# A change to a kernel

A Trainium2 kernel in Tile for eight cores. Each change is traced through the code before it is run; then its result is given, and at the end why.

## The inputs

From the reference program:

~~~python
kernel_name = 'mk_seq_preln_d1_jaxref_r4_9ed6d1'
_drawn_inputs = setup_float32
def setup_float32(seed: int=0):
    np.random.seed(seed)
    _w = jnp.asarray
    def _L0_attn_setup():
        import jax, jax.numpy as jnp
        import numpy as np
        DIM = 256
        HEADS = 16
        DIM_HEAD = 64
        DIM_INNER = HEADS * DIM_HEAD
        def rms_norm(x, gamma):
            eps = 1e-12
            norm = jnp.maximum(jnp.linalg.norm(x, axis=-1, keepdims=True), eps)
            return x / norm * x.shape[-1] ** 0.5 * (gamma + 1.0)
        key = jax.random.key(0)
        k1, k2, k3 = jax.random.split(key, 3)
        x = jax.random.normal(k1, (2, 512, DIM), dtype=jnp.float32)
        gamma = jnp.zeros((DIM,), dtype=jnp.float32)
        w_qkv = jax.random.normal(k2, (DIM, DIM_INNER * 3), dtype=jnp.float32) * DIM ** (-0.5)
        w_out = jax.random.normal(k3, (DIM_INNER, DIM), dtype=jnp.float32) * DIM_INNER ** (-0.5)
        return {'x': x, 'gamma': gamma, 'w_qkv': w_qkv, 'w_out': w_out}
    _L0_attn_in = _L0_attn_setup()
    def _L0_ffn_setup():
        import jax, jax.numpy as jnp
        import numpy as np
        NUM_EXPERTS = 8
        TOP_K = 2
        key = jax.random.key(0)
        ks = jax.random.split(key, 4)
        B, S, H, F = (4, 1024, 256, 1024)
        x = jax.random.normal(ks[0], (B, S, H), dtype=jnp.float32)
        router_w = jax.random.normal(ks[1], (H, NUM_EXPERTS), dtype=jnp.float32) * 0.02
        w1 = jax.random.normal(ks[2], (H, F), dtype=jnp.float32) * 0.02
        b1 = jnp.zeros((F,), dtype=jnp.float32)
        w2 = jax.random.normal(ks[3], (F, H), dtype=jnp.float32) * 0.02
        b2 = jnp.zeros((H,), dtype=jnp.float32)
        return {'x': x, 'router_w': router_w, 'w1': w1, 'b1': b1, 'w2': w2, 'b2': b2}
    _L0_ffn_in = _L0_ffn_setup()
    _d = {'L0_attn_x': _L0_attn_in['x'], 'L0_attn_gamma': _L0_attn_in['gamma'], 'L0_attn_w_qkv': _L0_attn_in['w_qkv'], 'L0_attn_w_out': _L0_attn_in['w_out'], 'L0_ffn_router_w': _L0_ffn_in['router_w'], 'L0_ffn_w1': _L0_ffn_in['w1'], 'L0_ffn_b1': _L0_ffn_in['b1'], 'L0_ffn_w2': _L0_ffn_in['w2'], 'L0_ffn_b2': _L0_ffn_in['b2']}
    _x0 = _d['L0_attn_x']
    _d['L0_attn_x'] = jax.random.normal(jax.random.fold_in(jax.random.key(0), 1), (8, 512, 256), dtype=_x0.dtype)
    del _x0
    return _d
def setup_float32(seed=0):
    import zlib
    import numpy as np
    out = dict(_drawn_inputs(seed))
    spreads = {'L0_attn_gamma': (0.0, 0.416), 'L0_ffn_b1': (0.0, 0.1), 'L0_ffn_b2': (0.0, 0.1)}
    factors = {'L0_ffn_router_w': 8.0}
    for name, (base, spread) in spreads.items():
        noise = np.random.default_rng([zlib.crc32(name.encode()), seed]).standard_normal(out[name].shape)
        drawn = base * np.exp(spread * noise) if base else spread * noise
        out[name] = jnp.asarray(drawn.astype(out[name].dtype))
    for name, factor in factors.items():
        out[name] = (out[name] * factor).astype(out[name].dtype)
    return out
def setup_inputs():
    return {k: jnp.asarray(v).astype(jnp.bfloat16) for k, v in setup_float32(0).items()}
~~~

## The kernel

This version passes the check below.

~~~python
import concourse.tile as tile
import concourse.bass as bass
from concourse import mybir
from concourse.masks import make_identity
from concourse.libnrt import PhysicalAddress, logical_to_physical_core_id
from concourse.replica_groups import get_dma_mask_from_physical
F32 = mybir.dt.float32
BF = mybir.dt.bfloat16
AF = mybir.ActivationFunctionType
ALU = mybir.AluOpType
AX = mybir.AxisListType
ET = mybir.EngineType
P = 128
D = 256
NT = 4
NP = 8
GROUPS = ((0, 2), (2, 1), (3, 1))
Z_LO = 1e-20
Z_HI = 1e30
FLAG = P
LN_EPS = 1e-5
RMS_FLOOR = 1e-12
def input_shard_spec():
    return {"L0_attn_x": (("core_a", "core_b", "hbm"), None, None)}
def kernel(tc, ins, outs):
    nc = tc.nc
    x_d = ins["L0_attn_x"]
    gamma_d = ins["L0_attn_gamma"]
    wqkv_d = ins["L0_attn_w_qkv"]
    wo_d = ins["L0_attn_w_out"]
    rw_d = ins["L0_ffn_router_w"]
    w1_d = ins["L0_ffn_w1"]
    b1_d = ins["L0_ffn_b1"]
    w2_d = ins["L0_ffn_w2"]
    b2_d = ins["L0_ffn_b2"]
    out_d = outs[0]
    from contextlib import ExitStack
    with ExitStack() as st:
        cst = st.enter_context(tc.sbuf_pool(name="cst", bufs=1))
        wk = st.enter_context(tc.sbuf_pool(name="wk", bufs=3))
        psS_p = st.enter_context(tc.psum_pool(name="psS", bufs=2))
        psM_p = st.enter_context(tc.psum_pool(name="psM", bufs=2))
        psX_p = st.enter_context(tc.psum_pool(name="psX", bufs=2))
        x = cst.tile([P, NT, D], BF, name="x")
        xv = x_d[0].rearrange("(p t) d -> p t d", p=P)
        nc.sync.dma_start(out=x[:, 0:2, :], in_=xv[:, 0:2, :])
        nc.sync.dma_start(out=x[:, 2:4, :], in_=xv[:, 2:4, :])
        wqkv = cst.tile([P, 2, 3 * 1024], BF, name="wqkv")
        wv3 = wqkv_d[:, :].rearrange("(k p) n -> p k n", p=P)
        gam = cst.tile([P, 2], BF, name="gam")
        for c0 in (0, 1024, 2048, 512, 1536, 2560):
            nc.sync.dma_start(out=wqkv[:, :, c0 : c0 + 512], in_=wv3[:, :, c0 : c0 + 512])
            if c0 == 0:
                nc.sync.dma_start(out=gam[:], in_=gamma_d[:].rearrange("(k p) -> p k", p=P))
        wo = cst.tile([P, NP, D], BF, name="wo")
        nc.sync.dma_start(out=wo[:], in_=wo_d[:, :].rearrange("(c p) n -> p c n", p=P))
        rw = cst.tile([P, 2, 8], BF, name="rw")
        nc.sync.dma_start(out=rw[:], in_=rw_d[:, :].rearrange("(k p) n -> p k n", p=P))
        b1 = cst.tile([P, 8], BF, name="b1")
        nc.sync.dma_start(out=b1[:], in_=b1_d[:].rearrange("(c p) -> p c", p=P))
        b2 = cst.tile([P, D], BF, name="b2")
        nc.sync.dma_start(out=b2[:], in_=b2_d[:].partition_broadcast(P))
        w1 = cst.tile([P, 2, 1024], BF, name="w1")
        nc.sync.dma_start(out=w1[:], in_=w1_d[:, :].rearrange("(k p) n -> p k n", p=P))
        w2 = cst.tile([P, 8, D], BF, name="w2")
        nc.sync.dma_start(out=w2[:], in_=w2_d[:, :].rearrange("(c p) n -> p c n", p=P))
        warm = cst.tile([P, 512], BF, name="warm")
        nc.vector.memset(warm[:], 0.5)
        ident = cst.tile([P, P], BF, name="ident")
        make_identity(nc, ident[:])
        half = cst.tile([P, 8], F32, name="half")
        nc.gpsimd.memset(half[:], -0.5)
        mone = cst.tile([P, 8], F32, name="mone")
        nc.gpsimd.memset(mone[:], -1.0)
        ebase = cst.tile([P, 8], F32, name="ebase")
        nc.gpsimd.memset(ebase[:], 2.718281828459045)
        ones = cst.tile([P, 1], BF, name="ones")
        nc.gpsimd.memset(ones[:], 1.0)
        V = cst.tile([P, NT, 16, 65], BF, name="V")
        nc.gpsimd.memset(V[:, :, :, 64:65], 1.0)
        scr = cst.tile([P, 8], F32, name="scr")
        nc.scalar.activation(scr[:, 0:1], warm[:, 0:1], AF.Sqrt)
        wps = psS_p.tile([P, 2, 512], F32, name="psS")
        for i in range(13):
            nc.tensor.matmul(wps[:, i % 2, :], lhsT=warm[:, 0:P], rhs=warm[:], start=True, stop=True)
        mv = cst.tile([P, NT, 2], F32, name="mv")
        bs4 = cst.tile([P, NT, 6], F32, name="bs4")
        for t in range(NT):
            nc.vector.bn_stats(bs4[:, t, :], x[:, t, :])
        for t in range(NT):
            nc.vector.bn_aggr(mv[:, t, :], bs4[:, t, :])
        ve = cst.tile([P, 2, NT], F32, name="ve")
        nc.vector.tensor_scalar(out=ve[:, 0, :], in0=mv[:, :, 1], scalar1=1e-36, scalar2=None, op0=ALU.max)
        nc.vector.tensor_scalar(out=ve[:, 1, :], in0=mv[:, :, 1], scalar1=LN_EPS, scalar2=None, op0=ALU.add)
        sq = cst.tile([P, 2, NT], F32, name="sq")
        nc.scalar.activation(sq[:], ve[:], AF.Sqrt)
        nc.scalar.activation(scr[:, 1:2], sq[:, 0, 0:1], AF.Exp, scale=-1.0)
        pw = cst.tile([P, 2, NT], F32, name="pw")
        nc.vector.reciprocal(pw[:], sq[:])
        sc = cst.tile([P, NT], F32, name="sc")
        nc.vector.scalar_tensor_tensor(out=sc[:], in0=pw[:, 1, :], scalar=16.0 / RMS_FLOOR, in1=pw[:, 0, :], op0=ALU.mult, op1=ALU.min)
        g1 = cst.tile([P, 2], F32, name="g1")
        nc.gpsimd.tensor_scalar(out=g1[:], in0=gam[:], scalar1=1.0, scalar2=None, op0=ALU.add)
        xn = cst.tile([P, NT, D], BF, name="xn")
        xnT = cst.tile([P, 2, 2, 256], BF, name="xnT")
        for t in range(NT):
            nc.vector.tensor_scalar(out=xn[:, t, :], in0=x[:, t, :], scalar1=mv[:, t, 0:1], scalar2=sc[:, t : t + 1], op0=ALU.subtract, op1=ALU.mult)
        for hf in range(2):
            pt = psX_p.tile([P, 2, 2, P], BF, name="psX")
            for t in range(2):
                for k in range(2):
                    nc.tensor.transpose(pt[:, k, t, :], xn[:, 2 * hf + t, k * P : (k + 1) * P], ident[:])
            nc.vector.tensor_scalar(out=xnT[:, 0, hf, :], in0=pt[:, 0, :, :].rearrange("p t n -> p (t n)"), scalar1=g1[:, 0:1], scalar2=None, op0=ALU.mult)
            nc.scalar.activation(xnT[:, 1, hf, :], pt[:, 1, :, :].rearrange("p t n -> p (t n)"), AF.Copy, scale=g1[:, 1:2])
        qT = [cst.tile([P, 512], BF, name=f"qT{i}") for i in range(NP)]
        kT = [cst.tile([P, 512], BF, name=f"kT{i}") for i in range(NP)]
        attnT = cst.tile([P, NP, 512], BF, name="attnT")
        R = cst.tile([P, 2, NP, 4], F32, name="R")
        x1 = cst.tile([P, NT, D], F32, name="x1")
        x1g = cst.tile([P, NT, D], F32, name="x1g")
        xq = cst.tile([P, NT, D], BF, name="xq")
        x2T = cst.tile([P, 2, 512], BF, name="x2T")
        hT = cst.tile([P, 8, 512], BF, name="hT")
        gate = cst.tile([P, NT], F32, name="gate")
        flag = cst.tile([1, 1], mybir.dt.int32, name="flag")
        y = [cst.tile([P, n * D], BF, name=f"y{g}") for g, (_, n) in enumerate(GROUPS)]
        def xT(k):
            return xnT[:, k, :, :].rearrange("p h n -> p (h n)")
        def proj_half(pool, nm, dst, col, hf, act):
            ps = pool.tile([P, 512], F32, name=nm)
            for k in range(2):
                nc.tensor.matmul(ps[:, 0:256], lhsT=wqkv[:, k, col : col + P], rhs=xnT[:, k, hf, :], start=k == 0, stop=k == 1)
            o = dst[:, hf * 256 : hf * 256 + 256]
            if act:
                nc.scalar.copy(o, ps[:, 0:256])
            else:
                nc.vector.tensor_copy(o, ps[:, 0:256])
        def proj(dst, col):
            ps = psM_p.tile([P, 512], F32, name="psM")
            for k in range(2):
                nc.tensor.matmul(ps[:], lhsT=wqkv[:, k, col : col + P], rhs=xT(k), start=k == 0, stop=k == 1)
            nc.vector.tensor_copy(dst[:], ps[:])
        def pqk(i):
            proj(qT[i], i * P)
            proj(kT[i], 1024 + i * P)
        def vproj(t, hf):
            ps = psM_p.tile([P, 512], F32, name="psM")
            for k in range(2):
                nc.tensor.matmul(ps[:], lhsT=xT(k)[:, t * P : (t + 1) * P], rhs=wqkv[:, k, 2048 + 512 * hf : 2560 + 512 * hf], start=k == 0, stop=k == 1)
            nc.vector.tensor_copy(V[:, t, 8 * hf : 8 * hf + 8, 0:64], ps[:].rearrange("p (h d) -> p h d", h=8))
        PT = {}
        def s_group(i, hf):
            pt = PT[i, hf] = wk.tile([P, 2, 2, 2, 256], BF, name="PT", bufs=7)
            for u in range(2):
                ps = psS_p.tile([P, 2, 2, 256], F32, name="psS")
                for j in range(2):
                    kt = 2 * u + j
                    for h in range(2):
                        nc.tensor.matmul(ps[:, h, j, :], lhsT=kT[i][64 * h : 64 * h + 64, kt * P : (kt + 1) * P], rhs=qT[i][64 * h : 64 * h + 64, hf * 256 : hf * 256 + 256], start=True, stop=True)
                nc.scalar.activation(pt[:, u, :, :, :], ps[:], AF.Exp, scale=0.125)
        ATT = {}
        def av(i, hf):
            ps = psX_p.tile([P, 512], F32, name="psX")
            for q in range(2):
                for h in range(2):
                    c = (2 * q + h) * 65
                    for kt in range(4):
                        nc.tensor.matmul(ps[:, c : c + 65], lhsT=PT[i, hf][:, kt // 2, h, kt % 2, q * P : (q + 1) * P], rhs=V[:, kt, 2 * i + h, :], start=kt == 0, stop=kt == 3)
            v = ps[:, 0:260].rearrange("p (g e) -> p g e", e=65)
            a = ATT[i, hf] = wk.tile([P, 4, 64], BF, name="att", bufs=5)
            nc.vector.reciprocal(R[:, hf, i, :], v[:, :, 64])
            nc.vector.tensor_tensor(out=a[:], in0=v[:, :, 0:64], in1=R[:, hf, i, :].unsqueeze(2).to_broadcast([P, 4, 64]), op=ALU.mult)
        def tr(i, hf):
            pt = psX_p.tile([P, 2, 256], BF, name="psX")
            for a in range(2):
                for q in range(2):
                    nc.tensor.transpose(pt[:, a, q * P : (q + 1) * P], ATT[i + a, hf][:, 2 * q : 2 * q + 2, :].rearrange("p h d -> p (h d)"), ident[:])
            nc.vector.tensor_copy(attnT[:, i : i + 2, hf * 256 : hf * 256 + 256], pt[:])
        def oproj(q):
            ps = psM_p.tile([P, 512], F32, name="psM")
            for c in range(NP):
                nc.tensor.matmul(ps[:, 0:D], lhsT=attnT[:, c, q * P : (q + 1) * P], rhs=wo[:, c, :], start=c == 0, stop=c == NP - 1)
            nc.vector.tensor_tensor(out=x1[:, q, :], in0=ps[:, 0:D], in1=x[:, q, :], op=ALU.add)
        def ln2(q):
            bs = wk.tile([P, 6], F32, name="bs")
            nc.vector.bn_stats(bs[:], x1[:, q, :])
            mv2 = wk.tile([P, 2], F32, name="mv2")
            nc.vector.bn_aggr(mv2[:], bs[:])
            rs = wk.tile([P, 2], F32, name="rs")
            nc.vector.tensor_scalar(out=rs[:, 0:1], in0=mv2[:, 1:2], scalar1=LN_EPS, scalar2=None, op0=ALU.add)
            nc.gpsimd.tensor_tensor(out=rs[:, 1:2], in0=rs[:, 0:1], in1=half[:, 0:1], op=ALU.pow)
            nc.vector.tensor_scalar(out=xq[:, q, :], in0=x1[:, q, :], scalar1=mv2[:, 0:1], scalar2=rs[:, 1:2], op0=ALU.subtract, op1=ALU.mult)
        def ln2t(q0):
            pt = psX_p.tile([P, 2, 256], BF, name="psX")
            for q in range(2):
                for k in range(2):
                    nc.tensor.transpose(pt[:, k, q * P : (q + 1) * P], xq[:, q0 + q, k * P : (k + 1) * P], ident[:])
            nc.vector.tensor_copy(x2T[:, :, q0 * P : q0 * P + 256], pt[:])
        def router(q0):
            ps = psX_p.tile([P, 512], F32, name="psX")
            for q in range(2):
                for k in range(2):
                    nc.tensor.matmul(ps[:, q * 8 : q * 8 + 8], lhsT=x2T[:, k, (q0 + q) * P : (q0 + q + 1) * P], rhs=rw[:, k, :], start=k == 0, stop=k == 1)
            srt = wk.tile([P, 2, 8], F32, name="srt")
            for q in range(2):
                nc.vector.max(srt[:, q, :], ps[:, q * 8 : q * 8 + 8])
            e = wk.tile([P, 4, 2], F32, name="e")
            nc.gpsimd.tensor_tensor(out=e[:, 0, :], in0=srt[:, :, 1], in1=srt[:, :, 0], op=ALU.subtract)
            nc.gpsimd.tensor_tensor(out=e[:, 1, :], in0=ebase[:, 0:2], in1=e[:, 0, :], op=ALU.pow)
            nc.gpsimd.tensor_scalar(out=e[:, 2, :], in0=e[:, 1, :], scalar1=1.0, scalar2=None, op0=ALU.add)
            nc.gpsimd.tensor_tensor(out=e[:, 3, :], in0=e[:, 2, :], in1=mone[:, 0:2], op=ALU.pow)
            nc.gpsimd.tensor_tensor(out=e[:, 0, :], in0=e[:, 1, :], in1=e[:, 3, :], op=ALU.mult)
            nc.gpsimd.tensor_tensor(out=gate[:, q0 : q0 + 2], in0=e[:, 0, :], in1=e[:, 3, :], op=ALU.add)
        def ffn1(q0, f0, pool, nm, nf):
            n = 2 * P
            ps = pool.tile([P, nf, n], F32, name=nm)
            for j in range(nf):
                for k in range(2):
                    nc.tensor.matmul(ps[:, j, :], lhsT=w1[:, k, (f0 + j) * P : (f0 + j + 1) * P], rhs=x2T[:, k, q0 * P : q0 * P + n], start=k == 0, stop=k == 1)
            for j in range(nf):
                nc.scalar.activation(hT[:, f0 + j, q0 * P : q0 * P + n], ps[:, j, :], AF.Gelu_apprx_tanh, bias=b1[:, f0 + j : f0 + j + 1])
        def gated(q):
            nc.vector.scalar_tensor_tensor(out=x1g[:, q, :], in0=b2[:], scalar=gate[:, q : q + 1], in1=x1[:, q, :], op0=ALU.mult, op1=ALU.add)
        def final(q, ps, yo):
            nc.vector.scalar_tensor_tensor(out=yo, in0=ps[:, 0:D], scalar=gate[:, q : q + 1], in1=x1g[:, q, :], op0=ALU.mult, op1=ALU.add)
        def ffn2_mm(q, f, ps):
            nc.tensor.matmul(ps[:, 0:D], lhsT=hT[:, f, q * P : (q + 1) * P], rhs=w2[:, f, :], start=f == 0, stop=f == 7)
        def ffn2(q, yo):
            ps = psM_p.tile([P, 512], F32, name="psM")
            for f in range(8):
                ffn2_mm(q, f, ps)
            final(q, ps, yo)
        def range_flag():
            ok = cst.tile([P, 4], F32, name="ok")
            okb = cst.tile([P, 1], BF, name="okb")
            r = R[:].rearrange("p a b c -> p (a b c)")
            nc.vector.tensor_reduce(out=ok[:, 0:1], in_=r, axis=AX.X, op=ALU.max)
            nc.vector.tensor_reduce(out=ok[:, 1:2], in_=r, axis=AX.X, op=ALU.min)
            nc.vector.tensor_scalar(out=ok[:, 2:3], in0=ok[:, 0:1], scalar1=1.0 / Z_LO, scalar2=None, op0=ALU.is_le)
            nc.vector.scalar_tensor_tensor(out=okb[:], in0=ok[:, 1:2], scalar=1.0 / Z_HI, in1=ok[:, 2:3], op0=ALU.is_ge, op1=ALU.mult)
            return okb
        def flag_mm(okb):
            ps = psX_p.tile([P, 512], F32, name="psX")
            nc.tensor.matmul(ps[0:1, 0:1], lhsT=okb[:], rhs=ones[:], start=True, stop=True)
            nc.vector.tensor_copy(flag[:], ps[0:1, 0:1])
        def safe_attention():
            for i in range(NP):
                for q in range(NT):
                    a = wk.tile([P, 2, 64], BF, name="satt")
                    for h in range(2):
                        ps = psS_p.tile([P, 2, 512], F32, name="psS")
                        nc.tensor.matmul(ps[:, 0, :], lhsT=qT[i][64 * h : 64 * h + 64, q * P : (q + 1) * P], rhs=kT[i][64 * h : 64 * h + 64, :], start=True, stop=True)
                        m = wk.tile([P, 3], F32, name="sm")
                        nc.vector.tensor_reduce(out=m[:, 0:1], in_=ps[:, 0, :], axis=AX.X, op=ALU.max)
                        nc.vector.tensor_scalar(out=m[:, 1:2], in0=m[:, 0:1], scalar1=-0.125, scalar2=None, op0=ALU.mult)
                        pr = wk.tile([P, 512], BF, name="spr")
                        nc.scalar.activation(pr[:], ps[:, 0, :], AF.Exp, scale=0.125, bias=m[:, 1:2])
                        pt = psX_p.tile([P, 512], BF, name="psX")
                        for kt in range(NT):
                            nc.tensor.transpose(pt[:, kt * P : (kt + 1) * P], pr[:, kt * P : (kt + 1) * P], ident[:])
                        pT = wk.tile([P, 512], BF, name="spT")
                        nc.vector.tensor_copy(pT[:], pt[:])
                        po = psM_p.tile([P, 512], F32, name="psM")
                        for kt in range(NT):
                            nc.tensor.matmul(po[:, 0:65], lhsT=pT[:, kt * P : (kt + 1) * P], rhs=V[:, kt, 2 * i + h, :], start=kt == 0, stop=kt == 3)
                        nc.vector.reciprocal(m[:, 2:3], po[:, 64:65])
                        nc.vector.tensor_scalar(out=a[:, h, :], in0=po[:, 0:64], scalar1=m[:, 2:3], scalar2=None, op0=ALU.mult)
                    pt = psX_p.tile([P, 512], BF, name="psX")
                    nc.tensor.transpose(pt[:, 0:P], a[:].rearrange("p h d -> p (h d)"), ident[:])
                    nc.vector.tensor_copy(attnT[:, i, q * P : (q + 1) * P], pt[:, 0:P])
        A, B = 0, 1
        order = ((0, A), (0, B), (1, A), (2, A), (1, B), (3, A), (4, A), (2, B), (5, A), (6, A), (3, B), (7, A), (4, B), (5, B), (6, B), (7, B))
        fill = {
            0: [(pqk, 1)],
            1: [(vproj, 0, 0), (vproj, 1, 0)],
            2: [(pqk, 2), (vproj, 2, 0), (vproj, 3, 0)],
            3: [(av, 0, A), (pqk, 3), (av, 0, B)],
            4: [(av, 1, A), (vproj, 0, 1), (vproj, 1, 1)],
            5: [(pqk, 4), (av, 2, A)],
            6: [(av, 1, B), (tr, 0, A), (vproj, 2, 1), (vproj, 3, 1)],
            7: [(pqk, 5), (av, 3, A)],
            8: [(pqk, 6), (av, 4, A), (tr, 2, A)],
            9: [(av, 2, B), (tr, 0, B), (av, 5, A)],
            10: [(pqk, 7), (tr, 4, A)],
            11: [(av, 6, A), (av, 3, B)],
            12: [(tr, 2, B), (av, 7, A)],
            13: [(av, 4, B), (tr, 6, A)],
            14: [(oproj, 0), (ln2, 0), (oproj, 1), (ln2, 1)],
            15: [(av, 5, B), (tr, 4, B), (ln2t, 0), (av, 6, B), (router, 0)],
        }
        with tc.manual_schedule(engines={ET.PE}):
            proj_half(psM_p, "psM", qT[0], 0, 0, False)
            proj_half(psM_p, "psM", kT[0], 1024, 0, True)
            proj_half(psX_p, "psX", kT[0], 1024, 1, True)
            proj_half(psX_p, "psX", qT[0], 0, 1, False)
            for g, (i, hf) in enumerate(order):
                s_group(i, hf)
                for f, *a in fill[g]:
                    f(*a)
            ffn1(0, 0, psS_p, "psS", 4)
            av(7, B)
            okb = range_flag()
            ffn1(0, 4, psS_p, "psS", 4)
            tr(6, B)
            flag_mm(okb)
            for q in (2, 3):
                oproj(q)
                ln2(q)
        fv = nc.values_load(flag[0:1, 0:1], engines=[ET.PE, ET.Activation, ET.DVE, ET.Pool], min_val=0, max_val=P)
        with tc.If(fv < FLAG):
            safe_attention()
            for q in range(NT):
                oproj(q)
                ln2(q)
            ln2t(0)
            router(0)
            ffn1(0, 0, psS_p, "psS", 4)
            ffn1(0, 4, psS_p, "psS", 4)
        recv = [cst.tile([P, 8, n * D], BF, name=f"recv{g}") for g, (_, n) in enumerate(GROUPS)]
        od = out_d[:, :, :].rearrange("b (p t) d -> p b (t d)", p=P)
        def exchange(cc, gs, first):
            for arm in tc.SwitchCoreId([ET.Pool, ET.SP], n=512):
                r = arm.logical % 8
                base = arm.logical - r
                if r:
                    dst = logical_to_physical_core_id(base, arm.node_id_4)
                    pa = PhysicalAddress.from_phys(dst, node_id=arm.node_id_4)
                    mask = get_dma_mask_from_physical(arm.pa.phys, dst)
                    for g in gs:
                        cc.remote_dma(recv[g][:, r, :], y[g][:], remote_sem=cc.sems[g], pid=pa.pnc, routing_id=pa.rid, dma_engine_mask=mask)
                else:
                    if first:
                        cc.wait_entry_barrier(synchronizes=[e[:] for e in recv])
                    cnt = 0
                    for q in range(1, 8):
                        s = logical_to_physical_core_id(base + q, arm.node_id_4)
                        cnt += bin(get_dma_mask_from_physical(s, arm.pa.phys)).count("1")
                    for g in gs:
                        q0, n = GROUPS[g]
                        c0, c1 = q0 * D, (q0 + n) * D
                        nc.sync.dma_start(out=od[:, 0, c0:c1], in_=y[g][:])
                        cc.wait_inc(cc.sems[g], cnt, acquire=[recv[g][:]])
                        nc.sync.dma_start(out=od[:, 1:8, c0:c1], in_=recv[g][:, 1:8, :])
        with tc.collective(replica_groups=[list(range(8))], shared_outs=[e[:] for e in recv], sems=len(GROUPS)) as cc:
            with tc.manual_schedule(engines={ET.PE}):
                gated(0)
                gated(1)
                ffn2(0, y[0][:, 0:D])
                ffn2(1, y[0][:, D : 2 * D])
                ln2t(2)
            exchange(cc, (0,), True)
            with tc.manual_schedule(engines={ET.PE}):
                ffn1(2, 0, psM_p, "psM", 2)
                router(2)
                ffn1(2, 2, psM_p, "psM", 2)
                ffn1(2, 4, psS_p, "psS", 2)
                ffn1(2, 6, psS_p, "psS", 2)
                gated(2)
                gated(3)
                pss = [psM_p.tile([P, 512], F32, name="psM") for _ in range(2)]
                for f in range(8):
                    for q in (2, 3):
                        ffn2_mm(q, f, pss[q - 2])
                final(2, pss[0], y[1][:])
                final(3, pss[1], y[2][:])
            exchange(cc, (1, 2), False)
~~~

## The check

Each version is built for the chip and then run in the instruction-level simulator with its race detector on. The run must end, and the outputs must be finite and agree with the reference within bounds. A version can fail by a data race, a semaphore race, a deadlock, NaN or inf, wrong values, a read of memory that it has not written, or a refusal by the build. The simulator fills memory that was never written with NaN and refuses most reads of bytes that still belong to an earlier tile. Tile gives a tile its slot at its first write; tiles of one tag take their slots in the order in which the code first writes them, while other ready work may be reordered; a deadlock over slots is found when the kernel is built. The race detector takes semaphore waits and drains, with what follows from them, as order. Queue order serves between TensorE's matmuls and transposes, except in the row-tile case below; on another engine it does not order a compute instruction's write after an earlier compute instruction's read, whatever the distance. It also counts as data races, when nothing orders them, two engines on one PSUM bank and 32-partition quadrant, reads included; two matmuls from different row tiles of one tiling mode into one bank and quadrant; and two Pool instructions in which different Q7 cores both read or both write the same 16 partitions, the cores being counted from each operand's start partition. A wait on an engine's compute instruction covers its earlier compute instructions. Most reads of SBUF or PSUM bytes last written under another tensor's name are refused, padding included.

## Change 1, to the kernel above

~~~diff
--- before.py
+++ after.py
@@ -76,8 +76,8 @@
         nc.gpsimd.memset(ebase[:], 2.718281828459045)
         ones = cst.tile([P, 1], BF, name="ones")
         nc.gpsimd.memset(ones[:], 1.0)
-        V = cst.tile([P, NT, 16, 65], BF, name="V")
-        nc.gpsimd.memset(V[:, :, :, 64:65], 1.0)
+        V = cst.tile([P, NT, NP, 2, 65], BF, name="V")
+        nc.gpsimd.memset(V[:, :, :, :, 64:65], 1.0)
         scr = cst.tile([P, 8], F32, name="scr")
         nc.scalar.activation(scr[:, 0:1], warm[:, 0:1], AF.Sqrt)
         wps = psS_p.tile([P, 2, 512], F32, name="psS")
@@ -112,8 +112,9 @@
                     nc.tensor.transpose(pt[:, k, t, :], xn[:, 2 * hf + t, k * P : (k + 1) * P], ident[:])
             nc.vector.tensor_scalar(out=xnT[:, 0, hf, :], in0=pt[:, 0, :, :].rearrange("p t n -> p (t n)"), scalar1=g1[:, 0:1], scalar2=None, op0=ALU.mult)
             nc.scalar.activation(xnT[:, 1, hf, :], pt[:, 1, :, :].rearrange("p t n -> p (t n)"), AF.Copy, scale=g1[:, 1:2])
-        qT = [cst.tile([P, 512], BF, name=f"qT{i}") for i in range(NP)]
-        kT = [cst.tile([P, 512], BF, name=f"kT{i}") for i in range(NP)]
+        qkT = cst.tile([P, 2, NP, 512], BF, name="qkT")
+        qT = [qkT[:, 0, i, :] for i in range(NP)]
+        kT = [qkT[:, 1, i, :] for i in range(NP)]
         attnT = cst.tile([P, NP, 512], BF, name="attnT")
         R = cst.tile([P, 2, NP, 4], F32, name="R")
         x1 = cst.tile([P, NT, D], F32, name="x1")
@@ -122,6 +123,7 @@
         x2T = cst.tile([P, 2, 512], BF, name="x2T")
         hT = cst.tile([P, 8, 512], BF, name="hT")
         gate = cst.tile([P, NT], F32, name="gate")
+        mv2 = cst.tile([P, NT, 4], F32, name="mv2")
         flag = cst.tile([1, 1], mybir.dt.int32, name="flag")
         y = [cst.tile([P, n * D], BF, name=f"y{g}") for g, (_, n) in enumerate(GROUPS)]
         def xT(k):
@@ -135,19 +137,22 @@
                 nc.scalar.copy(o, ps[:, 0:256])
             else:
                 nc.vector.tensor_copy(o, ps[:, 0:256])
-        def proj(dst, col):
+        def proj(dst, col, act):
             ps = psM_p.tile([P, 512], F32, name="psM")
             for k in range(2):
                 nc.tensor.matmul(ps[:], lhsT=wqkv[:, k, col : col + P], rhs=xT(k), start=k == 0, stop=k == 1)
-            nc.vector.tensor_copy(dst[:], ps[:])
+            if act:
+                nc.scalar.copy(dst[:], ps[:])
+            else:
+                nc.vector.tensor_copy(dst[:], ps[:])
         def pqk(i):
-            proj(qT[i], i * P)
-            proj(kT[i], 1024 + i * P)
+            proj(kT[i], 1024 + i * P, i >= 2)
+            proj(qT[i], i * P, False)
         def vproj(t, hf):
             ps = psM_p.tile([P, 512], F32, name="psM")
             for k in range(2):
                 nc.tensor.matmul(ps[:], lhsT=xT(k)[:, t * P : (t + 1) * P], rhs=wqkv[:, k, 2048 + 512 * hf : 2560 + 512 * hf], start=k == 0, stop=k == 1)
-            nc.vector.tensor_copy(V[:, t, 8 * hf : 8 * hf + 8, 0:64], ps[:].rearrange("p (h d) -> p h d", h=8))
+            nc.vector.tensor_copy(V[:, t, 4 * hf : 4 * hf + 4, :, 0:64], ps[:].rearrange("p (i h d) -> p i h d", i=4, h=2))
         PT = {}
         def s_group(i, hf):
             pt = PT[i, hf] = wk.tile([P, 2, 2, 2, 256], BF, name="PT", bufs=7)
@@ -165,9 +170,9 @@
                 for h in range(2):
                     c = (2 * q + h) * 65
                     for kt in range(4):
-                        nc.tensor.matmul(ps[:, c : c + 65], lhsT=PT[i, hf][:, kt // 2, h, kt % 2, q * P : (q + 1) * P], rhs=V[:, kt, 2 * i + h, :], start=kt == 0, stop=kt == 3)
+                        nc.tensor.matmul(ps[:, c : c + 65], lhsT=PT[i, hf][:, kt // 2, h, kt % 2, q * P : (q + 1) * P], rhs=V[:, kt, i, h, :], start=kt == 0, stop=kt == 3)
             v = ps[:, 0:260].rearrange("p (g e) -> p g e", e=65)
-            a = ATT[i, hf] = wk.tile([P, 4, 64], BF, name="att", bufs=5)
+            a = ATT[i, hf] = wk.tile([P, 4, 64], BF, name="att", bufs=10)
             nc.vector.reciprocal(R[:, hf, i, :], v[:, :, 64])
             nc.vector.tensor_tensor(out=a[:], in0=v[:, :, 0:64], in1=R[:, hf, i, :].unsqueeze(2).to_broadcast([P, 4, 64]), op=ALU.mult)
         def tr(i, hf):
@@ -181,15 +186,14 @@
             for c in range(NP):
                 nc.tensor.matmul(ps[:, 0:D], lhsT=attnT[:, c, q * P : (q + 1) * P], rhs=wo[:, c, :], start=c == 0, stop=c == NP - 1)
             nc.vector.tensor_tensor(out=x1[:, q, :], in0=ps[:, 0:D], in1=x[:, q, :], op=ALU.add)
-        def ln2(q):
+        def ln2a(q):
             bs = wk.tile([P, 6], F32, name="bs")
             nc.vector.bn_stats(bs[:], x1[:, q, :])
-            mv2 = wk.tile([P, 2], F32, name="mv2")
-            nc.vector.bn_aggr(mv2[:], bs[:])
-            rs = wk.tile([P, 2], F32, name="rs")
-            nc.vector.tensor_scalar(out=rs[:, 0:1], in0=mv2[:, 1:2], scalar1=LN_EPS, scalar2=None, op0=ALU.add)
-            nc.gpsimd.tensor_tensor(out=rs[:, 1:2], in0=rs[:, 0:1], in1=half[:, 0:1], op=ALU.pow)
-            nc.vector.tensor_scalar(out=xq[:, q, :], in0=x1[:, q, :], scalar1=mv2[:, 0:1], scalar2=rs[:, 1:2], op0=ALU.subtract, op1=ALU.mult)
+            nc.vector.bn_aggr(mv2[:, q, 0:2], bs[:])
+            nc.vector.tensor_scalar(out=mv2[:, q, 2:3], in0=mv2[:, q, 1:2], scalar1=LN_EPS, scalar2=None, op0=ALU.add)
+            nc.gpsimd.tensor_tensor(out=mv2[:, q, 3:4], in0=mv2[:, q, 2:3], in1=half[:, 0:1], op=ALU.pow)
+        def ln2b(q):
+            nc.vector.tensor_scalar(out=xq[:, q, :], in0=x1[:, q, :], scalar1=mv2[:, q, 0:1], scalar2=mv2[:, q, 3:4], op0=ALU.subtract, op1=ALU.mult)
         def ln2t(q0):
             pt = psX_p.tile([P, 2, 256], BF, name="psX")
             for q in range(2):
@@ -244,12 +248,18 @@
             nc.tensor.matmul(ps[0:1, 0:1], lhsT=okb[:], rhs=ones[:], start=True, stop=True)
             nc.vector.tensor_copy(flag[:], ps[0:1, 0:1])
         def safe_attention():
-            for i in range(NP):
-                for q in range(NT):
+            with tc.For_i(0, NP, 1) as i:
+                with tc.For_i(0, NT, 1) as q:
+                    i1, qs = bass.ds(i, 1), bass.ds(q * P, P)
                     a = wk.tile([P, 2, 64], BF, name="satt")
+                    sq1 = wk.tile([P, P], BF, name="sq1")
+                    nc.vector.tensor_copy(sq1[:], qkT[:, 0, i1, qs])
+                    sk1 = wk.tile([P, 512], BF, name="sk1")
+                    nc.vector.tensor_copy(sk1[:], qkT[:, 1, i1, :])
                     for h in range(2):
+                        hs = slice(64 * h, 64 * h + 64)
                         ps = psS_p.tile([P, 2, 512], F32, name="psS")
-                        nc.tensor.matmul(ps[:, 0, :], lhsT=qT[i][64 * h : 64 * h + 64, q * P : (q + 1) * P], rhs=kT[i][64 * h : 64 * h + 64, :], start=True, stop=True)
+                        nc.tensor.matmul(ps[:, 0, :], lhsT=sq1[hs, :], rhs=sk1[hs, :], start=True, stop=True)
                         m = wk.tile([P, 3], F32, name="sm")
                         nc.vector.tensor_reduce(out=m[:, 0:1], in_=ps[:, 0, :], axis=AX.X, op=ALU.max)
                         nc.vector.tensor_scalar(out=m[:, 1:2], in0=m[:, 0:1], scalar1=-0.125, scalar2=None, op0=ALU.mult)
@@ -262,33 +272,33 @@
                         nc.vector.tensor_copy(pT[:], pt[:])
                         po = psM_p.tile([P, 512], F32, name="psM")
                         for kt in range(NT):
-                            nc.tensor.matmul(po[:, 0:65], lhsT=pT[:, kt * P : (kt + 1) * P], rhs=V[:, kt, 2 * i + h, :], start=kt == 0, stop=kt == 3)
+                            nc.tensor.matmul(po[:, 0:65], lhsT=pT[:, kt * P : (kt + 1) * P], rhs=V[:, kt, i1, h, :], start=kt == 0, stop=kt == 3)
                         nc.vector.reciprocal(m[:, 2:3], po[:, 64:65])
                         nc.vector.tensor_scalar(out=a[:, h, :], in0=po[:, 0:64], scalar1=m[:, 2:3], scalar2=None, op0=ALU.mult)
                     pt = psX_p.tile([P, 512], BF, name="psX")
                     nc.tensor.transpose(pt[:, 0:P], a[:].rearrange("p h d -> p (h d)"), ident[:])
-                    nc.vector.tensor_copy(attnT[:, i, q * P : (q + 1) * P], pt[:, 0:P])
+                    nc.vector.tensor_copy(attnT[:, i1, qs], pt[:, 0:P])
         A, B = 0, 1
-        order = ((0, A), (0, B), (1, A), (2, A), (1, B), (3, A), (4, A), (2, B), (5, A), (6, A), (3, B), (7, A), (4, B), (5, B), (6, B), (7, B))
+        order = ((0, A), (0, B), (1, A), (1, B), (2, A), (3, A), (4, A), (2, B), (5, A), (6, A), (7, A), (3, B), (4, B), (5, B), (6, B), (7, B))
         fill = {
             0: [(pqk, 1)],
-            1: [(vproj, 0, 0), (vproj, 1, 0)],
-            2: [(pqk, 2), (vproj, 2, 0), (vproj, 3, 0)],
-            3: [(av, 0, A), (pqk, 3), (av, 0, B)],
-            4: [(av, 1, A), (vproj, 0, 1), (vproj, 1, 1)],
-            5: [(pqk, 4), (av, 2, A)],
-            6: [(av, 1, B), (tr, 0, A), (vproj, 2, 1), (vproj, 3, 1)],
-            7: [(pqk, 5), (av, 3, A)],
-            8: [(pqk, 6), (av, 4, A), (tr, 2, A)],
-            9: [(av, 2, B), (tr, 0, B), (av, 5, A)],
-            10: [(pqk, 7), (tr, 4, A)],
-            11: [(av, 6, A), (av, 3, B)],
-            12: [(tr, 2, B), (av, 7, A)],
-            13: [(av, 4, B), (tr, 6, A)],
-            14: [(oproj, 0), (ln2, 0), (oproj, 1), (ln2, 1)],
-            15: [(av, 5, B), (tr, 4, B), (ln2t, 0), (av, 6, B), (router, 0)],
+            1: [(pqk, 2), (vproj, 0, 0)],
+            2: [(vproj, 1, 0), (vproj, 2, 0), (vproj, 3, 0)],
+            3: [(pqk, 3), (av, 0, A)],
+            4: [(pqk, 4), (av, 0, B)],
+            5: [(vproj, 0, 1), (vproj, 1, 1), (av, 1, A)],
+            6: [(pqk, 5), (av, 1, B)],
+            7: [(pqk, 6), (vproj, 2, 1), (vproj, 3, 1)],
+            8: [(pqk, 7), (av, 2, A)],
+            9: [(av, 3, A), (av, 4, A), (tr, 0, A)],
+            10: [(av, 2, B), (tr, 2, A), (av, 5, A)],
+            11: [(av, 6, A), (tr, 0, B)],
+            12: [(av, 7, A), (tr, 4, A), (av, 3, B)],
+            13: [(tr, 6, A), (oproj, 0), (ln2a, 0)],
+            14: [(oproj, 1), (ln2a, 1), (tr, 2, B)],
+            15: [(av, 4, B), (ln2b, 0), (ln2b, 1), (av, 5, B)],
         }
-        with tc.manual_schedule(engines={ET.PE}):
+        with tc.manual_schedule(engines={ET.PE, ET.DVE, ET.Activation}):
             proj_half(psM_p, "psM", qT[0], 0, 0, False)
             proj_half(psM_p, "psM", kT[0], 1024, 0, True)
             proj_half(psX_p, "psX", kT[0], 1024, 1, True)
@@ -297,25 +307,38 @@
                 s_group(i, hf)
                 for f, *a in fill[g]:
                     f(*a)
+            ln2t(0)
+            tr(4, B)
+            av(6, B)
             ffn1(0, 0, psS_p, "psS", 4)
             av(7, B)
+            router(0)
             okb = range_flag()
             ffn1(0, 4, psS_p, "psS", 4)
             tr(6, B)
             flag_mm(okb)
-            for q in (2, 3):
-                oproj(q)
-                ln2(q)
-        fv = nc.values_load(flag[0:1, 0:1], engines=[ET.PE, ET.Activation, ET.DVE, ET.Pool], min_val=0, max_val=P)
+            oproj(2)
+            ln2a(2)
+            oproj(3)
+            ln2a(3)
+            gated(0)
+            gated(1)
+            ffn2(0, y[0][:, 0:D])
+            ffn2(1, y[0][:, D : 2 * D])
+        fv = nc.values_load(flag[0:1, 0:1], min_val=0, max_val=P)
         with tc.If(fv < FLAG):
             safe_attention()
             for q in range(NT):
                 oproj(q)
-                ln2(q)
+                ln2a(q)
+                ln2b(q)
             ln2t(0)
             router(0)
             ffn1(0, 0, psS_p, "psS", 4)
             ffn1(0, 4, psS_p, "psS", 4)
+            for q in range(2):
+                gated(q)
+                ffn2(q, y[0][:, q * D : (q + 1) * D])
         recv = [cst.tile([P, 8, n * D], BF, name=f"recv{g}") for g, (_, n) in enumerate(GROUPS)]
         od = out_d[:, :, :].rearrange("b (p t) d -> p b (t d)", p=P)
         def exchange(cc, gs, first):
@@ -343,10 +366,8 @@
                         nc.sync.dma_start(out=od[:, 1:8, c0:c1], in_=recv[g][:, 1:8, :])
         with tc.collective(replica_groups=[list(range(8))], shared_outs=[e[:] for e in recv], sems=len(GROUPS)) as cc:
             with tc.manual_schedule(engines={ET.PE}):
-                gated(0)
-                gated(1)
-                ffn2(0, y[0][:, 0:D])
-                ffn2(1, y[0][:, D : 2 * D])
+                ln2b(2)
+                ln2b(3)
                 ln2t(2)
             exchange(cc, (0,), True)
             with tc.manual_schedule(engines={ET.PE}):
~~~

### Trace

1. Hunks in diff order.
- `V` becomes `[P, NT, NP, 2, 65]`, and its ones-column memset follows.
- `qT`/`kT` become slices of one tile `qkT [P, 2, NP, 512]`.
- New persistent tile `mv2 [P, NT, 4]` in `cst`.
- `proj` gains `act`; `pqk` projects k first, with its copy on ScalarE for i >= 2; `vproj` writes a 4-D slice of `V`.
- `av` indexes `V[:, kt, i, h, :]`; tag `att` goes from 5 to 10 slots.
- `ln2` splits into `ln2a` and `ln2b`.
- `safe_attention` becomes two nested `For_i` loops with new tags `sq1`, `sk1`.
- `order` and `fill` are rewritten; the manual schedule also covers DVE and Activation.
- The tail moves: `router(0)`, `gated(0/1)` and `ffn2(0/1)` come before the `If` and are repeated inside it. `values_load` loses its engine list.
- The first block in the collective now has `ln2b(2)`, `ln2b(3)`, `ln2t(2)`.

2. `V` layout. Old head index 2i+h had offset (2i+h)*65 inside a t row of 1040 elements. The new one is i*130 + h*65, the same bytes. The memset has free counts 4, 8, 2, 1 with steps 1040, 130, 65, 1. Is that too many dims? The Trainium skill describes an operand as a 4-D layout of step/count pairs apart from the partitions, so four pairs fit. `vproj` writes `[P,4,2,64]` from `ps` rearranged `p (i h d)`: three free dims on each side. For hf = 1 it covers i = 4..7, heads 8..15, as before. Closed.

3. `qkT`. `qT[i] = qkT[:, 0, i, :]` is a `[P, 512]` access pattern; `dst[:]` and `dst[:, hf*256 : ...]` slice it further, and `qT[i][64*h : 64*h+64, ...]` keeps partitions in dim 0. Could sharing one tile add dependencies that form a cycle? A later projection writes a plane that no earlier s_group reads. Even with dependencies taken over the whole tile, each edge would point from earlier to later code, so no cycle arises.

4. Producers before consumers in the new order.
- s_group(1,A) at g=2 needs `pqk(1)` (g=0); (2,A) at 4 needs `pqk(2)` (1); (3,A) at 5 needs `pqk(3)` (3); (4,A) at 6 needs `pqk(4)` (4); (5,A) at 8 needs `pqk(5)` (6); (6,A) at 9 needs `pqk(6)` (7); (7,A) at 10 needs `pqk(7)` (8).
- `av(0,A)` at 3 needs vproj(0..3, 0), placed at 1 and 2. `av(4,A)` at 9 needs vproj(0..3, 1), at 5 and 7.
- `tr(0,A)` at 9 has av 0A (3) and 1A (5). `tr(2,A)` at 10 has 2A (8), 3A (9). `tr(0,B)` at 11 has 0B (4), 1B (6). `tr(4,A)` at 12 has 4A (9), 5A (10). `tr(6,A)` at 13 has 6A (11), 7A (12). `tr(2,B)` at 14 has 2B (10), 3B (12). `tr(4,B)` after the loop has 4B and 5B (15). `tr(6,B)` follows av 6B and 7B.
- `oproj(0)` at 13 follows all four A transposes. `oproj(2)` follows `tr(6,B)`. `range_flag` follows `av(7,B)`, so all of `R` is written.
Every read has its write earlier in code. Closed.

5. `PT`, 7 slots. Live counts at each s_group: 1, 2, 3, 4, 4, 4, 4, 4, 5, 5, 4, 3, 3, 2, 3, 4. Under strict rotation, g=7 reuses the slot of (0,A), freed at g=3; g=11 reuses (2,A), freed at 8; g=12 reuses (3,A), freed at 9; g=15 reuses (5,A), freed at 10. All are freed earlier in code. Closed.

6. `att`, 10 slots. The av order is 0A 0B 1A 1B 2A 3A 4A 2B 5A 6A 7A 3B 4B 5B 6B 7B. The eleventh, 7A at g=12, takes 0A's slot, freed by `tr(0,A)` at 9. The twelfth, 3B, takes 1A's, freed by `tr(0,A)` at 9. 6B takes 0B's and 7B takes 1B's, both freed at 11. Closed.

7. Can fixing PE, DVE and Activation in code order make a deadlock? All three follow one sequence, and by steps 4 to 6 every data and slot edge points forward in it. Pool is free, and its work (the pow in `ln2a`, the `router` chain) depends only on earlier DVE results; `gated(0)` waits for `gate` from `router(0)`, which is earlier. PSUM tiles (`psS`, `psM`, `psX`, two slots each, 4+2+2 banks) are each drained inside the helper that opens them. No cycle.

8. `mv2`. DVE writes columns 0:2 through bn_aggr, then 2:3; Pool writes 3:4; `ln2b` reads 0:1 and 3:4. Each q has its own row, so no other q's `ln2a` overwrites a value before the late `ln2b(2)`, `ln2b(3)`. Pool operands all start at partition 0, so the Q7 cores agree on partitions. All DVE SBUF inputs start in quadrant 0. Closed.

9. Tail. `ffn2(0)` reads `hT[:, 0:8, 0:128]`, written by the two ffn1 calls, and `x1g` from `gated(0)`. Inside the `If`, `x1`, `xq`, `x2T`, `gate`, `hT`, `x1g` and `y[0]` are recomputed in that order, so `y[0]` is right on either path. `ln2b(2)` after the `If` reads `x1` and `mv2` as the taken branch left them. `exchange(cc, (0,), True)` reads `y[0]` later, with its wait counts unchanged.

10. The `If`. Dynamic loops take part on all engines, so the loss of `engines=[...]` matches: SP would also need the condition. On these inputs the flag should be 128 and the branch skipped, but it is still built. `sq1` and `sk1` are each fully written by DVE before the matmul; their slices `hs` start at partition 0 or 64, equal for both operands. `bass.ds(q * P, P)` reaches at most 384+128 = 512, and `i` at most 7. Is a shape refused? `qkT[:, 0, i1, qs]` is `[P,1,128]` against `sq1[:]` `[P,128]`, and `V[:, kt, i1, h, :]` is `[P,1,65]` against a `[P,65]` output. Element counts agree; whether the builder insists on equal rank is not shown, and the Trainium skill does not say. This stays a residual risk.

11. Space. `att` grows by 5 × 512 B, `sq1` and `sk1` add 3 × 1280 B, and `mv2` 64 B. The growth is about 6.4 KB in a total near 150 KiB, against about 208 KiB usable. Closed.

12. Numbers. The k copy on ScalarE instead of DVE still rounds fp32 to bf16; every other formula is the same.

13. Forecast: no fault is found on the executed path. The riskiest new accesses are the loop-indexed operands in `safe_attention`, closed for bounds by `bass.ds(i, 1)` and `bass.ds(q * P, P)`, with a build refusal over the size-1 dim the main remaining doubt. For the manual order, the reuse of `att` for 3B is closed by `9: [(av, 3, A), (av, 4, A), (tr, 0, A)]`. A pass is expected.

Verdict before the run: it passes the check (chance of passing: 80 in 100).

### Result

The version passed the check.

## Why change 1 passed

A near version deadlocked:

~~~text
concourse.bass_interp.DeadlockException: Deadlock detected!
Tile att_575 (needed by I-577, InstTensorTensor from kernel.py::177) is waiting for a slot of tag 'att' (without tag= or offset=, a tile's tag is its name) of pool 'wk' (bufs=5); all of that tag's slots are held by att_349, att_390, att_431, att_472, att_542.
Tile psX_598 (needed by I-599, InstMatmult from kernel.py::182) is waiting for a slot of tag 'psX' (without tag= or offset=, a tile's tag is its name) of pool 'psX' (bufs=2); all of that tag's slots are held by psX_558, psX_578.
If the tiles on a line above must be live at the same time, raise bufs= for their tag or give some of them another tag.
[cut]
~~~

From that version to this one:

~~~diff
--- before.py
+++ after.py
@@ -173,5 +173,5 @@
                         nc.tensor.matmul(ps[:, c : c + 65], lhsT=PT[i, hf][:, kt // 2, h, kt % 2, q * P : (q + 1) * P], rhs=V[:, kt, i, h, :], start=kt == 0, stop=kt == 3)
             v = ps[:, 0:260].rearrange("p (g e) -> p g e", e=65)
-            a = ATT[i, hf] = wk.tile([P, 4, 64], BF, name="att", bufs=5)
+            a = ATT[i, hf] = wk.tile([P, 4, 64], BF, name="att", bufs=10)
             nc.vector.reciprocal(R[:, hf, i, :], v[:, :, 64])
             nc.vector.tensor_tensor(out=a[:], in0=v[:, :, 0:64], in1=R[:, hf, i, :].unsqueeze(2).to_broadcast([P, 4, 64]), op=ALU.mult)
~~~

The change could most easily have broken in the attention tiles. Fill entry `9: [(av, 3, A), (av, 4, A), (tr, 0, A)]` puts two `av` calls ahead of the first transpose. The calls before it are 0A, 0B, 1A, 1B and 2A, so seven `att` tiles are live when `tr(0,A)` is reached. From there the count never rises above 7, and `bufs=10` covers it.

The near version had `bufs=5`. Its message lists five held tiles. They are 0A, 0B, 1A, 1B and 2A, the first five in code order, since nothing frees an `att` tile before `tr(0,A)`. `att_575`, needed by I-577 (the multiply in `av`), is then 3A's, the sixth. Its slot could come only from `tr(0,A)`, whose `psX_598` waited because both `psX` slots were held, by the `ps` tiles of `av(3,A)` and `av(4,A)`, the two `psX` tiles that the code opens just before it. Those are drained by DVE multiplies that themselves need `att` slots, so the wait closes on itself. The rule comes from the message: a tile waits until a slot of its tag is released. The build found the cycle, so nothing reached a chip.

In the earlier kernel five slots sufficed: `6: [(av, 1, B), (tr, 0, A), ...]` transposes when exactly five are live (0A, 0B, 1A, 2A, 1B).

The trace in hindsight. The forecast was right. Step 6 decided it: with ten slots the eleventh tile, 7A at g=12, reuses 0A's, freed at g=9, and 3B reuses 1A's, also freed at g=9. It did not state the peak, which is 7 at g=9. Steps 4 and 5 recount correctly.

Step 7 is false in "each drained inside the helper that opens them": `wps` is opened outside any helper and never read, and `pss` is drained by `final`.

Step 10 left equal rank as a doubt and guessed that the flag is 128. The pass settles that the build takes the size-1 dims; whether the branch was taken, and so whether `safe_attention` is right, is not shown by the result (not run as far as shown).

To carry over. When a reordering moves `av` calls ahead of the transpose that frees their tiles, count the live tiles of the tag at each such point against `bufs`, and check whether the freeing call needs a PSUM slot held by the waiting calls.
